# A change to a kernel

A Trainium2 kernel in raw Bass. Each change is traced through the code before it is run; then its result is given, and at the end why.

## The inputs

The reference program's inputs, by name, type and shape:

~~~text
x: float32 [32, 64, 1024]
cond_128: float32 [32, 128]
L0_cond_W0: float32 [128, 128]
L0_cond_b0: float32 [128]
L0_cond_W1: float32 [128, 128]
L0_cond_b1: float32 [128]
L0_cond_W2: float32 [128, 8]
L0_cond_b2: float32 [8]
L0_cond_weight: float32 [8, 64, 64, 1]
L0_cond_bias_k: float32 [8, 64]
L0_ffn_W_base: float32 [1024, 1024]
L0_ffn_gate_W: float32 [8, 1024]
L0_ffn_A: float32 [8, 8, 1024]
L0_ffn_B: float32 [8, 1024, 8]
~~~

## The kernel

This version passes the check below.

~~~python
import concourse.bass as bass
from concourse import mybir
from contextlib import ExitStack
F32 = mybir.dt.float32
F32R = mybir.dt.float32r
U32 = mybir.dt.uint32
I32 = mybir.dt.int32
ACT = mybir.ActivationFunctionType
ALU = mybir.AluOpType
AX = mybir.AxisListType
P = 128
BATCH, CH, D = 32, 64, 1024
TOK = BATCH * CH
TILES = TOK // P
PAIRS = TILES // 2
KC = D // P
K = 8
E, R = 8, 8
ER = E * R
SCALING = 2.0
HID = 128
GZ = E + ER
OG = P // K // 2
NG = CH // OG
REP = P // K
AGG_BANK = 2
G = 3
WIDTH = [364, 366, 366]
FIRST = [0, 364, 730]
NCOL = GZ + D
assert sum(WIDTH) == NCOL
SKIP = [GZ, 0, 0]
OUT0 = [0, WIDTH[0] - GZ, WIDTH[0] - GZ + WIDTH[1]]
OUTN = [WIDTH[0] - GZ, WIDTH[1], WIDTH[2]]
C_EMB, C_W0, C_W1, C_W2 = 0, 32, 160, 288
C_B0, C_B1, C_B2 = 296, 297, 298
C_MLP = 306
C_BK = 306
C_WL = C_BK + P
C_ALL = C_WL + NG * P
PC = 2
PIECES = G * KC // PC
PER_G = KC // PC
def build(nc, x, xt, wext, bt, small, out):
    x_t = x.rearrange("b c h -> (b c) h").rearrange("(t p) h -> t p h", p=P)
    out_t = out.rearrange("b c h -> (b c) h").rearrange("(t p) h -> t p h", p=P)
    with ExitStack() as ctx:
        def sb(name, shape, dt=F32):
            return ctx.enter_context(nc.sbuf_tensor(name, shape, dt))
        def ps(name):
            return ctx.enter_context(nc.psum_tensor(name, [P, 512], F32))
        def sem(name):
            return ctx.enter_context(nc.semaphore(name))
        w_raw = sb("w_raw", [P, KC * NCOL])
        w_hi = sb("w_hi", [P, KC * NCOL], F32R)
        w_lo = sb("w_lo", [P, KC * NCOL], F32R)
        fold = sb("fold", [P, PC * max(WIDTH)])
        w_part = sb("w_part", [P, NCOL])
        part_hi = sb("part_hi", [P, NCOL], F32R)
        part_lo = sb("part_lo", [P, NCOL], F32R)
        w_sum = sb("w_sum", [P, NCOL])
        b_hi = sb("b_hi", [P, D], F32R)
        b_lo = sb("b_lo", [P, D], F32R)
        xt_raw = sb("xt_raw", [P, 2, D])
        xt_hi = sb("xt_hi", [P, 2, D], F32R)
        xt_lo = sb("xt_lo", [P, 2, D], F32R)
        x_nat = sb("x_nat", [P, 2, D])
        z_hi = sb("z_hi", [P, NCOL], F32R)
        z_lo = sb("z_lo", [P, NCOL], F32R)
        out_sb = sb("out_sb", [P, 2, D])
        agg = sb("agg", [P, TILES, CH])
        blk_hi = sb("blk_hi", [P, 2, P], F32R)
        blk_lo = sb("blk_lo", [P, 2, P], F32R)
        bias = sb("bias", [P, TILES])
        par = sb("par", [P, C_ALL])
        act_g = sb("act_g", [P, 2, BATCH])
        ones = sb("ones", [1, BATCH])
        ones_r = sb("ones_r", [P, P], F32R)
        att_max = sb("att_max", [BATCH, 1])
        att_exp = sb("att_exp", [BATCH, K])
        att_sum = sb("att_sum", [BATCH, 1])
        att_inv = sb("att_inv", [BATCH, 1])
        att_rep = sb("att_rep", [BATCH, REP, K])
        att_t = sb("att_t", [P, BATCH])
        att_diag = sb("att_diag", [P, OG, TILES])
        ident32 = sb("ident32", [BATCH, BATCH])
        group_mask = sb("group_mask", [P, REP])
        ident = sb("ident", [P, P])
        ident_r = sb("ident_r", [P, P], F32R)
        expert_i = sb("expert_i", [P, E], I32)
        expert_no = sb("expert_no", [P, E])
        logits = sb("logits", [P, E])
        z_a = sb("z_a", [P, ER])
        top = sb("top", [P, 8])
        top_at = sb("top_at", [P, 8], U32)
        onehot = sb("onehot", [P, 2, E])
        ratio = sb("ratio", [P, 1])
        denom = sb("denom", [P, 1])
        weight = sb("weight", [P, 2])
        gate_a = sb("gate_a", [P, E])
        gate = sb("gate", [P, E])
        lora = sb("lora", [P, ER])
        lora_split = sb("lora_split", [P, 2, ER], F32R)
        lora_t = sb("lora_t", [P, P], F32R)
        z_ps = [ps(f"z_ps{g}") for g in range(G)]
        o_ps = [ps(f"o_ps{g}") for g in range(G)]
        t_ps = ps("t_ps")
        s_ps = ps("s_ps")
        mlp_loaded = sem("mlp_loaded")
        par_loaded = sem("par_loaded")
        bt_loaded = sem("bt_loaded")
        x0_loaded = [sem("x0_loaded_first"), sem("x0_loaded_second")]
        xt_loaded = [sem("xt_loaded_even"), sem("xt_loaded_odd")]
        xn_loaded = [sem("xn_loaded_even"), sem("xn_loaded_odd")]
        w_loaded = [sem(f"w_loaded{n}") for n in range(PIECES)]
        out_stored = [sem("out_stored_even"), sem("out_stored_odd")]
        consts = sem("consts")
        ones_ready = sem("ones_ready")
        zeros_ready = sem("zeros_ready")
        expert_ready = sem("expert_ready")
        ident_ready = sem("ident_ready")
        mlp_mm = sem("mlp_mm")
        mlp_g = sem("mlp_g")
        att_step = sem("att_step")
        att_exped = sem("att_exped")
        att_mm = sem("att_mm")
        diag_ready = sem("diag_ready")
        bias_mm = sem("bias_mm")
        bias_ready = sem("bias_ready")
        agg_mm = sem("agg_mm")
        agg_ready = sem("agg_ready")
        w0_hi_ready = sem("w0_hi_ready")
        w_hi_ready = sem("w_hi_ready")
        w_lo_ready = sem("w_lo_ready")
        fold_step = sem("fold_step")
        part_hi_ready = sem("part_hi_ready")
        part_lo_ready = sem("part_lo_ready")
        sum_mm = sem("sum_mm")
        sum_ready = sem("sum_ready")
        b_hi_ready = sem("b_hi_ready")
        b_lo_ready = sem("b_lo_ready")
        x_hi_ready = sem("x_hi_ready")
        x_lo_ready = sem("x_lo_ready")
        x0_hi_ready = sem("x0_hi_ready")
        x01_lo_ready = sem("x01_lo_ready")
        x_biased = sem("x_biased")
        z_done = sem("z_done")
        z_hi_ready = sem("z_hi_ready")
        z_lo_ready = sem("z_lo_ready")
        blk_hi_ready = sem("blk_hi_ready")
        blk_lo_ready = sem("blk_lo_ready")
        o_done = sem("o_done")
        gate_step = sem("gate_step")
        ratio_ready = sem("ratio_ready")
        lora_t_mm = sem("lora_t_mm")
        lora_t_ready = sem("lora_t_ready")
        main_done = sem("main_done")
        evacuated = sem("evacuated")
        GATE_STEPS = 13
        def w_cols(w, g, k):
            at = KC * FIRST[g] + k * WIDTH[g]
            return w[:, at:at + WIDTH[g]]
        def piece(w, n):
            g, q = n // PER_G, n % PER_G
            at = KC * FIRST[g] + q * PC * WIDTH[g]
            return w[:, at:at + PC * WIDTH[g]]
        def x_half(half):
            return slice(half * D // 2, (half + 1) * D // 2)
        def z_cols(z, g):
            return z[:, FIRST[g]:FIRST[g] + WIDTH[g]]
        block = ctx.enter_context(nc.Block())
        @block.sync
        def _(sp):
            def load_xt(t, parity):
                sp.dma_start(xt_raw[:, parity, :], xt[t]).then_inc(xt_loaded[parity], 16)
            def load_xn(t, parity):
                sp.dma_start(x_nat[:, parity, :], x_t[t]).then_inc(xn_loaded[parity], 16)
            sp.dma_start(par[:, 0:C_MLP], small[:, 0:C_MLP]).then_inc(mlp_loaded, 16)
            for n in range(PIECES):
                if n < 2:
                    cols = x_half(n)
                    sp.dma_start(xt_raw[:, 0, cols], xt[0][:, cols]).then_inc(x0_loaded[n], 16)
                sp.dma_start(piece(w_raw, n), piece(wext, n)).then_inc(w_loaded[n], 16)
                if n == PER_G - 1:
                    sp.dma_start(par[:, C_MLP:C_ALL], small[:, C_MLP:C_ALL]).then_inc(par_loaded, 16)
            load_xt(1, 1)
            for half in range(2):
                sp.dma_start(out_sb[half * ER:(half + 1) * ER, 0, :], bt).then_inc(bt_loaded, 16)
            load_xn(0, 0)
            load_xn(1, 1)
            for t in range(2):
                sp.wait_ge(x01_lo_ready, 2 * (t + 1))
                load_xt(t + 2, t)
            def step(j, parity, load_t=True, load=True):
                t = 2 * j + parity
                if load_t:
                    sp.wait_ge(x_lo_ready, t - 2)
                    load_xt(t + 1, 1 - parity)
                sp.wait_ge(evacuated, G * t)
                sp.dma_start(out_t[t - 1], out_sb[:, 1 - parity, :]).then_inc(out_stored[1 - parity], 16)
                if load:
                    load_xn(t + 1, 1 - parity)
            step(0, 1, load_t=False)
            step(1, 0, load_t=False)
            step(1, 1)
            with sp.Fori(2, PAIRS - 1) as j:
                step(j, 0)
                step(j, 1)
            step(PAIRS - 1, 0)
            step(PAIRS - 1, 1, load_t=False, load=False)
            for g in range(G):
                sp.wait_ge(evacuated, G * (TILES - 1) + g + 1)
                cols = slice(OUT0[g], OUT0[g] + OUTN[g])
                sp.dma_start(out_t[TILES - 1][:, cols], out_sb[:, 1, cols]).then_inc(out_stored[1], 16)
            sp.wait_ge(out_stored[0], PAIRS * 16)
            sp.wait_ge(out_stored[1], (PAIRS - 1 + G) * 16)
        @block.gpsimd
        def _(pool):
            nc.gpsimd.memset(ones[:, :], 1.0).then_inc(consts, 1)
            nc.gpsimd.memset(ones_r[:, :].bitcast(F32), 1.0).then_inc(ones_ready, 1)
            nc.gpsimd.memset(ident32[:, :], 0.0).then_inc(consts, 1)
            nc.gpsimd.memset(group_mask[:, :], 1.0).then_inc(consts, 1)
            nc.gpsimd.memset(ident[:, :], 0.0).then_inc(consts, 1)
            nc.gpsimd.memset(blk_hi[:, :, :].bitcast(U32), 0).then_inc(zeros_ready, 1)
            nc.gpsimd.memset(blk_lo[:, :, :].bitcast(U32), 0).then_inc(zeros_ready, 1)
            pool.wait_ge(consts, 4)
            nc.gpsimd.affine_select(out=ident32[:, :], in_=ident32[:, :], compare_op=ALU.not_equal, fill=1.0,
                                    base=0, pattern=[[-1, BATCH]], channel_multiplier=1).then_inc(consts, 1)
            nc.gpsimd.affine_select(out=group_mask[:, :], in_=group_mask[:, :], compare_op=ALU.is_ge, fill=0.0,
                                    base=0, pattern=[[-K, REP]], channel_multiplier=1).then_inc(consts, 1)
            pool.wait_ge(consts, 6)
            nc.gpsimd.affine_select(out=group_mask[:, :], in_=group_mask[:, :], compare_op=ALU.is_ge, fill=0.0,
                                    base=K - 1, pattern=[[K, REP]], channel_multiplier=-1).then_inc(consts, 1)
            nc.gpsimd.affine_select(out=ident[:, :], in_=ident[:, :], compare_op=ALU.not_equal, fill=1.0,
                                    base=0, pattern=[[-1, P]], channel_multiplier=1).then_inc(consts, 1)
            nc.gpsimd.iota(expert_i[:, :], pattern=[[1, E]], base=0, channel_multiplier=0).then_inc(consts, 1)
            pool.wait_ge(consts, 9)
            nc.gpsimd.tensor_copy(expert_no[:, :], expert_i[:, :]).then_inc(expert_ready, 1)
            def x_low(t, parity):
                pool.wait_ge(x_hi_ready, t)
                nc.gpsimd.tensor_tensor(xt_lo[:, parity, :], xt_raw[:, parity, :],
                                        xt_hi[:, parity, :].bitcast(F32), ALU.subtract).then_inc(x_lo_ready, 1)
            def fold_group(g):
                width = PC * WIDTH[g]
                n0 = PER_G * g
                pool.wait_ge(w_loaded[n0], 16)
                for q in range(1, PER_G):
                    pool.wait_ge(w_loaded[n0 + q], 16)
                    if q > 1:
                        pool.wait_ge(fold_step, n0 + q - 1)
                    nc.gpsimd.tensor_tensor(fold[:, 0:width], piece(w_raw, n0) if q == 1 else fold[:, 0:width],
                                            piece(w_raw, n0 + q), ALU.add).then_inc(fold_step, 1)
                pool.wait_ge(fold_step, n0 + PER_G - 1)
                nc.gpsimd.tensor_tensor(z_cols(w_part, g), fold[:, 0:WIDTH[g]], fold[:, WIDTH[g]:width],
                                        ALU.add).then_inc(fold_step, 1)
                pool.wait_ge(part_hi_ready, g + 1)
                nc.gpsimd.tensor_tensor(z_cols(part_lo, g), z_cols(w_part, g), z_cols(part_hi, g).bitcast(F32),
                                        ALU.subtract).then_inc(part_lo_ready, 1)
            for g in range(G):
                fold_group(g)
            with pool.Fori(1, PAIRS) as j:
                x_low(2 * j, 0)
                x_low(2 * j + 1, 1)
        @block.scalar
        def _(act):
            def x_high(j, parity, first=False):
                t = 2 * j + parity
                act.wait_ge(xt_loaded[parity], (j + parity) * 16)
                if not first:
                    act.wait_ge(z_done, G * (t - 1))
                nc.scalar.activation(xt_hi[:, parity, :], xt_raw[:, parity, :], ACT.Copy).then_inc(x_hi_ready, 1)
            def w_high(n):
                act.wait_ge(w_loaded[n], 16)
                nc.scalar.activation(piece(w_hi, n), piece(w_raw, n), ACT.Copy).then_inc(w_hi_ready, 1)
            def z_high(t, g, first=False):
                act.wait_ge(z_done, G * t + g + 1)
                if not first:
                    act.wait_ge(o_done, G * (t - 1) + g + 1)
                nc.scalar.activation(z_cols(z_hi, g), z_ps[g][:, 0:WIDTH[g]], ACT.Copy).then_inc(z_hi_ready, 1)
            def block_high(t, parity, first=False):
                if not first:
                    act.wait_ge(o_done, G * (t - 1))
                for s in range(2):
                    rows = slice(CH * s, CH * (s + 1))
                    nc.scalar.activation(blk_hi[rows, parity, rows],
                                         agg[rows, bass.ds(t, 1), :].rearrange("p t c -> p (t c)"),
                                         ACT.Copy).then_inc(blk_hi_ready, 1)
            def part_high(g):
                act.wait_ge(fold_step, PER_G * (g + 1))
                nc.scalar.activation(z_cols(part_hi, g), z_cols(w_part, g), ACT.Copy).then_inc(part_hi_ready, 1)
            def sum_copy(g):
                act.wait_ge(sum_mm, g + 1)
                nc.scalar.activation(z_cols(w_sum, g), s_ps[:, 0:WIDTH[g]], ACT.Copy).then_inc(sum_ready, 1)
            def step(j, parity, last=False):
                t = 2 * j + parity
                z_high(t - 1, 2)
                act.wait_ge(lora_t_mm, t)
                nc.scalar.activation(lora_t[:, :], t_ps[:, 0:P], ACT.Copy).then_inc(lora_t_ready, 1)
                if not last:
                    x_high(j + parity, 1 - parity)
                z_high(t, 0)
                block_high(t, parity)
                if last:
                    ratio_exp(t)
                    z_high(t, 1)
                else:
                    z_high(t, 1)
                    ratio_exp(t)
            def ratio_exp(t):
                act.wait_ge(gate_step, GATE_STEPS * t + 3)
                nc.scalar.activation(ratio[:, 0:1], top[:, 0:1], ACT.Exp, bias=top[:, 1:2],
                                     scale=-1.0).then_inc(ratio_ready, 1)
            nc.scalar.preload_act_table(ACT.Gelu)
            act.wait_ge(mlp_loaded, 16)
            for layer, at in ((0, C_B0), (1, C_B1)):
                act.wait_ge(mlp_mm, layer + 1)
                nc.scalar.activation(act_g[:, layer, :], s_ps[:, BATCH * layer:BATCH * (layer + 1)], ACT.Gelu,
                                     bias=par[:, at:at + 1]).then_inc(mlp_g, 1)
            nc.scalar.preload_act_table(ACT.Exp)
            w_high(1)
            act.wait_ge(att_step, 1)
            nc.scalar.activation(att_exp[:, :], s_ps[0:BATCH, 64:64 + K], ACT.Exp, bias=att_max[:, 0:1],
                                 accum_out=att_sum[:, 0:1]).then_inc(att_exped, 1)
            w_high(2)
            w_high(3)
            w_high(4)
            w_high(5)
            z_high(0, 0, first=True)
            for g in range(NG // AGG_BANK):
                act.wait_ge(agg_mm, g + 1)
                n = AGG_BANK * OG
                src = (o_ps + [t_ps])[g][:, 0:n * TILES].rearrange("p (o t) -> p t o", o=n)
                nc.scalar.activation(agg[:, :, n * g:n * (g + 1)], src, ACT.Copy).then_inc(agg_ready, 1)
                if g < PER_G - 2:
                    w_high(PER_G + g + 2)
                if g == 2:
                    part_high(0)
            act.wait_ge(zeros_ready, 2)
            act.wait_ge(agg_ready, NG // AGG_BANK)
            block_high(0, 0, first=True)
            for n in range(2 * PER_G, PIECES):
                w_high(n)
                if n == 2 * PER_G + 2:
                    z_high(0, 1, first=True)
            sum_copy(0)
            x_high(0, 1, first=True)
            act.wait_ge(consts, 8)
            nc.scalar.activation(ident_r[:, :], ident[:, :], ACT.Copy).then_inc(ident_ready, 1)
            ratio_exp(0)
            part_high(1)
            act.wait_ge(bt_loaded, 32)
            nc.scalar.activation(b_hi[:, :], out_sb[:, 0, :], ACT.Copy).then_inc(b_hi_ready, 1)
            z_high(0, 2, first=True)
            act.wait_ge(lora_t_mm, 1)
            nc.scalar.activation(lora_t[:, :], t_ps[:, 0:P], ACT.Copy).then_inc(lora_t_ready, 1)
            sum_copy(1)
            x_high(1, 0)
            block_high(1, 1, first=True)
            z_high(1, 0)
            part_high(2)
            z_high(1, 1)
            ratio_exp(1)
            sum_copy(2)
            with act.Fori(1, PAIRS - 1) as j:
                step(j, 0)
                step(j, 1)
            step(PAIRS - 1, 0)
            step(PAIRS - 1, 1, last=True)
            act.wait_ge(lora_t_mm, TILES)
            nc.scalar.activation(lora_t[:, :], t_ps[:, 0:P], ACT.Copy).then_inc(lora_t_ready, 1)
            z_high(TILES - 1, 2)
        @block.vector
        def _(dve):
            def x_low(t, half):
                cols = x_half(half)
                nc.vector.tensor_tensor(xt_lo[:, t, cols], xt_raw[:, t, cols],
                                        xt_hi[:, t, cols].bitcast(F32), ALU.subtract).then_inc(x01_lo_ready, 1)
            def w_low(n):
                dve.wait_ge(w0_hi_ready if n == 0 else w_hi_ready, max(n, 1))
                nc.vector.tensor_tensor(piece(w_lo, n), piece(w_raw, n), piece(w_hi, n).bitcast(F32),
                                        ALU.subtract).then_inc(w_lo_ready, 1)
            def z_low(t, g):
                dve.wait_ge(z_hi_ready, G * t + g + 1)
                nc.vector.tensor_tensor(z_cols(z_lo, g), z_ps[g][:, 0:WIDTH[g]], z_cols(z_hi, g).bitcast(F32),
                                        ALU.subtract).then_inc(z_lo_ready, 1)
            def block_low(t, parity):
                dve.wait_ge(blk_hi_ready, 2 * t + 2)
                for s in range(2):
                    rows = slice(CH * s, CH * (s + 1))
                    nc.vector.tensor_tensor(blk_lo[rows, parity, rows],
                                            agg[rows, bass.ds(t, 1), :].rearrange("p t c -> p (t c)"),
                                            blk_hi[rows, parity, rows].bitcast(F32),
                                            ALU.subtract).then_inc(blk_lo_ready, 1)
            def x_bias(j, parity, cols=slice(0, D)):
                t = 2 * j + parity
                dve.wait_ge(xn_loaded[parity], (j + 1) * 16)
                nc.vector.scalar_tensor_tensor(x_nat[:, parity, cols], w_sum[:, GZ + cols.start:GZ + cols.stop],
                                               bias[:, bass.ds(t, 1)], x_nat[:, parity, cols],
                                               ALU.mult, ALU.add).then_inc(x_biased, 1)
            def gating(t):
                base = GATE_STEPS * t
                dve.wait_ge(o_done, G * t + 1)
                nc.vector.scalar_tensor_tensor(logits[:, :], w_sum[:, 0:E], bias[:, bass.ds(t, 1)],
                                               o_ps[0][:, 0:E], ALU.mult, ALU.add).then_inc(gate_step, 1)
                dve.wait_ge(gate_step, base + 1)
                nc.vector.scalar_tensor_tensor(z_a[:, :], w_sum[:, E:GZ], bias[:, bass.ds(t, 1)],
                                               o_ps[0][:, E:GZ], ALU.mult, ALU.add).then_inc(gate_step, 1)
                nc.vector.max(top[:, :], logits[:, :]).then_inc(gate_step, 1)
                dve.wait_ge(ratio_ready, t + 1)
                nc.vector.tensor_scalar(denom[:, :], ratio[:, :], 1.0, 1.0 / SCALING,
                                        ALU.add, ALU.mult).then_inc(gate_step, 1)
                nc.vector.max_index(top_at[:, :], top[:, :], logits[:, :]).then_inc(gate_step, 1)
                dve.wait_ge(gate_step, base + 4)
                nc.vector.reciprocal(weight[:, 0:1], denom[:, :]).then_inc(gate_step, 1)
                dve.wait_ge(gate_step, base + 5)
                nc.vector.tensor_tensor(onehot[:, :, :], expert_no[:, None, :].to_broadcast([P, 2, E]),
                                        top_at[:, 0:2, None].to_broadcast([P, 2, E]),
                                        ALU.is_equal).then_inc(gate_step, 1)
                dve.wait_ge(gate_step, base + 6)
                nc.vector.tensor_tensor(weight[:, 1:2], weight[:, 0:1], ratio[:, :],
                                        ALU.mult).then_inc(gate_step, 1)
                dve.wait_ge(gate_step, base + 7)
                nc.vector.tensor_scalar(gate_a[:, :], onehot[:, 0, :], weight[:, 0:1], None,
                                        ALU.mult).then_inc(gate_step, 1)
                dve.wait_ge(gate_step, base + 9)
                nc.vector.scalar_tensor_tensor(gate[:, :], onehot[:, 1, :], weight[:, 1:2], gate_a[:, :],
                                               ALU.mult, ALU.add).then_inc(gate_step, 1)
                dve.wait_ge(gate_step, base + 10)
                nc.vector.tensor_tensor(lora[:, :].rearrange("p (e r) -> p e r", r=R),
                                        z_a[:, :].rearrange("p (e r) -> p e r", r=R),
                                        gate[:, :, None].to_broadcast([P, E, R]),
                                        ALU.mult).then_inc(gate_step, 1)
                dve.wait_ge(gate_step, base + 11)
                nc.vector.tensor_copy(lora_split[:, 0, :], lora[:, :]).then_inc(gate_step, 1)
                dve.wait_ge(gate_step, base + 12)
                nc.vector.tensor_tensor(lora_split[:, 1, :], lora[:, :], lora_split[:, 0, :].bitcast(F32),
                                        ALU.subtract).then_inc(gate_step, 1)
            def add_out(j, parity, first=False, groups=range(G)):
                t = 2 * j + parity
                dve.wait_ge(x_biased, t + G)
                if not first:
                    dve.wait_ge(out_stored[parity], j * 16)
                for g in groups:
                    cols = slice(OUT0[g], OUT0[g] + OUTN[g])
                    dve.wait_ge(main_done, G * t + g + 1)
                    nc.vector.tensor_tensor(out_sb[:, parity, cols], o_ps[g][:, SKIP[g]:SKIP[g] + OUTN[g]],
                                            x_nat[:, parity, cols], ALU.add).then_inc(evacuated, 1)
            def step(j, parity, early=False, last=False):
                t = 2 * j + parity
                z_low(t - 1, 2)
                x_bias(j, parity)
                z_low(t, 0)
                block_low(t, parity)
                add_out(j - 1 + parity, 1 - parity, first=early)
                if last:
                    gating(t)
                    z_low(t, 1)
                else:
                    z_low(t, 1)
                    gating(t)
            def x0_high(half):
                cols = x_half(half)
                dve.wait_ge(x0_loaded[half], 16)
                nc.vector.tensor_copy(xt_hi[:, 0, cols], xt_raw[:, 0, cols]).then_inc(x0_hi_ready, 1)
                dve.wait_ge(x0_hi_ready, half + 1)
            x0_high(0)
            x_low(0, 0)
            dve.wait_ge(w_loaded[0], 16)
            nc.vector.tensor_copy(piece(w_hi, 0), piece(w_raw, 0)).then_inc(w0_hi_ready, 1)
            w_low(0)
            dve.wait_ge(mlp_mm, 3)
            nc.vector.tensor_reduce(att_max[:, 0:1], s_ps[0:BATCH, 64:64 + K], AX.X, ALU.max,
                                    negate=True).then_inc(att_step, 1)
            x0_high(1)
            x_low(0, 1)
            w_low(1)
            dve.wait_ge(att_exped, 1)
            nc.vector.reciprocal(att_inv[:, :], att_sum[:, :]).then_inc(att_step, 1)
            dve.wait_ge(att_step, 2)
            nc.vector.tensor_scalar(att_rep[:, :, :], att_exp[:, None, :].to_broadcast([BATCH, REP, K]),
                                    att_inv[:, 0:1], None, ALU.mult).then_inc(att_step, 1)
            w_low(2)
            w_low(3)
            dve.wait_ge(att_mm, 1)
            nc.vector.tensor_copy(att_t[:, :], s_ps[:, 96:96 + BATCH]).then_inc(att_step, 1)
            dve.wait_ge(att_step, 4)
            dve.wait_ge(consts, 7)
            for s in range(2):
                rows = slice(CH * s, CH * (s + 1))
                att_s = att_t[rows, :].rearrange("p (t s) -> p t s", s=2)[:, :, s]
                nc.vector.tensor_tensor(att_diag[rows, :, :],
                                        group_mask[rows, OG * s:OG * (s + 1), None].to_broadcast([CH, OG, TILES]),
                                        att_s[:, None, :].to_broadcast([CH, OG, TILES]),
                                        ALU.mult).then_inc(diag_ready, 1)
            w_low(PER_G)
            dve.wait_ge(bias_mm, 1)
            for s in range(2):
                rows = slice(CH * s, CH * (s + 1))
                src = s_ps[rows, 128:128 + BATCH].rearrange("p (t s) -> p t s", s=2)[:, :, s]
                nc.vector.tensor_copy(bias[rows, :], src).then_inc(bias_ready, 1)
            z_low(0, 0)
            for n in range(PER_G + 1, 2 * PER_G):
                w_low(n)
            block_low(0, 0)
            for n in range(2 * PER_G, PIECES):
                w_low(n)
                if n == 2 * PER_G + 2:
                    z_low(0, 1)
            dve.wait_ge(x_hi_ready, 1)
            x_low(1, 0)
            x_low(1, 1)
            dve.wait_ge(expert_ready, 1)
            dve.wait_ge(bias_ready, 2)
            dve.wait_ge(sum_ready, 1)
            gating(0)
            dve.wait_ge(b_hi_ready, 1)
            nc.vector.tensor_tensor(b_lo[:, :], out_sb[:, 0, :], b_hi[:, :].bitcast(F32),
                                    ALU.subtract).then_inc(b_lo_ready, 1)
            def first_tile_out(g):
                cols = slice(OUT0[g], OUT0[g] + OUTN[g])
                dve.wait_ge(sum_ready, g + 1)
                x_bias(0, 0, cols)
                dve.wait_ge(x_biased, g + 1)
                dve.wait_ge(main_done, g + 1)
                nc.vector.tensor_tensor(out_sb[:, 0, cols], o_ps[g][:, SKIP[g]:SKIP[g] + OUTN[g]],
                                        x_nat[:, 0, cols], ALU.add).then_inc(evacuated, 1)
            z_low(0, 2)
            block_low(1, 1)
            z_low(1, 0)
            first_tile_out(0)
            first_tile_out(1)
            z_low(1, 1)
            gating(1)
            first_tile_out(2)
            x_bias(0, 1)
            step(1, 0, early=True)
            step(1, 1)
            with dve.Fori(2, PAIRS - 1) as j:
                step(j, 0)
                step(j, 1)
            step(PAIRS - 1, 0)
            step(PAIRS - 1, 1, last=True)
            add_out(PAIRS - 1, 1, groups=range(1))
            z_low(TILES - 1, G - 1)
            add_out(PAIRS - 1, 1, groups=range(1, G - 1))
            cols = slice(OUT0[G - 1], D)
            dve.wait_ge(o_done, G * TILES)
            nc.vector.tensor_tensor(out_sb[:, 1, cols], o_ps[G - 1][:, 0:WIDTH[G - 1]], x_nat[:, 1, cols],
                                    ALU.add).then_inc(evacuated, 1)
        @block.tensor
        def _(pe):
            def z_group(t, parity, g, chunks=range(KC), by_piece=False, bank_free=False):
                if not bank_free:
                    pe.wait_ge(z_lo_ready, G * (t - 1) + g + 1)
                for k in chunks:
                    if by_piece and k % PC == 0:
                        pe.wait_ge(w_lo_ready, PER_G * g + k // PC + 1)
                    hi = xt_hi[:, parity, k * P:(k + 1) * P]
                    lo = xt_lo[:, parity, k * P:(k + 1) * P]
                    dst = z_ps[g][:, 0:WIDTH[g]]
                    nc.tensor.matmul(dst, hi, w_cols(w_hi, g, k), start=(k == 0), stop=False)
                    nc.tensor.matmul(dst, hi, w_cols(w_lo, g, k), start=False, stop=False)
                    last = nc.tensor.matmul(dst, lo, w_cols(w_hi, g, k), start=False, stop=(k == KC - 1))
                if k == KC - 1:
                    last.then_inc(z_done, 1)
            def o_group(t, parity, g, bank_free=False, start=True):
                pe.wait_ge(z_hi_ready, G * t + g + 1)
                if g == 0:
                    pe.wait_ge(blk_lo_ready, 2 * (t + 1))
                if not bank_free:
                    pe.wait_ge(evacuated, G * (t - 1) + g + 1)
                dst = o_ps[g][:, 0:WIDTH[g]]
                nc.tensor.matmul(dst, blk_hi[:, parity, :], z_cols(z_hi, g), start=start, stop=False,
                                 skip_group_check=True)
                nc.tensor.matmul(dst, blk_lo[:, parity, :], z_cols(z_hi, g), start=False, stop=False,
                                 skip_group_check=True)
                pe.wait_ge(z_lo_ready, G * t + g + 1)
                nc.tensor.matmul(dst, blk_hi[:, parity, :], z_cols(z_lo, g), start=False, stop=not start,
                                 skip_group_check=True).then_inc(o_done, 1)
            def lora_groups(t, groups=range(G)):
                pe.wait_ge(lora_t_ready, t + 1)
                for g in groups:
                    cols = slice(OUT0[g], OUT0[g] + OUTN[g])
                    dst = o_ps[g][:, SKIP[g]:SKIP[g] + OUTN[g]]
                    nc.tensor.matmul(dst, lora_t[:, :], b_hi[:, cols], start=False, stop=False,
                                     skip_group_check=True)
                    nc.tensor.matmul(dst, lora_t[:, :], b_lo[:, cols], start=False, stop=True,
                                     skip_group_check=True).then_inc(main_done, 1)
            def transpose_lora(t):
                pe.wait_ge(gate_step, GATE_STEPS * (t + 1))
                nc.tensor.matmul(t_ps[:, 0:P], lora_split[:, :, :].rearrange("p a c -> p (a c)"), ident_r[:, :],
                                 start=True, stop=True).then_inc(lora_t_mm, 1)
            def step(j, parity):
                t = 2 * j + parity
                pe.wait_ge(x_lo_ready, t - 1)
                z_group(t, parity, 0)
                o_group(t - 1, 1 - parity, 2)
                lora_groups(t - 1)
                z_group(t, parity, 1)
                o_group(t, parity, 0)
                z_group(t, parity, 2)
                o_group(t, parity, 1)
                transpose_lora(t)
            def row_sums(g):
                if g > 0:
                    pe.wait_ge(sum_ready, g)
                pe.wait_ge(part_lo_ready, g + 1)
                nc.tensor.matmul(s_ps[:, 0:WIDTH[g]], ones_r[:, :], z_cols(part_hi, g), start=True, stop=False)
                nc.tensor.matmul(s_ps[:, 0:WIDTH[g]], ones_r[:, :], z_cols(part_lo, g),
                                 start=False, stop=True).then_inc(sum_mm, 1)
            def warm(n):
                for _ in range(n):
                    nc.tensor.matmul(t_ps[:, :], ones_r[:, :], ones_r[:, None, :].to_broadcast([P, 4, P]),
                                     start=True, stop=True)
            pe.wait_ge(ones_ready, 1)
            warm(5)
            pe.wait_ge(mlp_loaded, 16)
            nc.tensor.matmul(s_ps[:, 0:BATCH], par[:, C_W0:C_W0 + HID], par[:, C_EMB:C_EMB + BATCH],
                             start=True, stop=True).then_inc(mlp_mm, 1)
            warm(1)
            pe.wait_ge(mlp_g, 1)
            nc.tensor.matmul(s_ps[:, BATCH:2 * BATCH], par[:, C_W1:C_W1 + HID], act_g[:, 0, :],
                             start=True, stop=True).then_inc(mlp_mm, 1)
            warm(2)
            pe.wait_ge(mlp_g, 2)
            pe.wait_ge(consts, 1)
            nc.tensor.matmul(s_ps[0:BATCH, 64:64 + K], act_g[:, 1, :], par[:, C_W2:C_W2 + K],
                             start=True, stop=False)
            nc.tensor.matmul(s_ps[0:BATCH, 64:64 + K], ones[:, :], par[0:1, C_B2:C_B2 + K],
                             start=False, stop=True).then_inc(mlp_mm, 1)
            warm(1)
            pe.wait_ge(x01_lo_ready, 1)
            z_group(0, 0, 0, chunks=range(PC + 1), by_piece=True, bank_free=True)
            pe.wait_ge(att_step, 3)
            pe.wait_ge(consts, 5)
            nc.tensor.matmul(s_ps[:, 96:96 + BATCH], att_rep[:, :, :].rearrange("b o k -> b (o k)"),
                             ident32[:, :], start=True, stop=True).then_inc(att_mm, 1)
            z_group(0, 0, 0, chunks=range(PC + 1, KC // 2), by_piece=True, bank_free=True)
            pe.wait_ge(x01_lo_ready, 2)
            z_group(0, 0, 0, chunks=range(KC // 2, KC), by_piece=True, bank_free=True)
            pe.wait_ge(att_step, 4)
            pe.wait_ge(par_loaded, 16)
            nc.tensor.matmul(s_ps[:, 128:128 + BATCH], par[0:K, C_BK:C_BK + P], att_t[0:K, :],
                             start=True, stop=True).then_inc(bias_mm, 1)
            pe.wait_ge(diag_ready, 2)
            for g in range(NG):
                bank = (o_ps + [t_ps])[g // AGG_BANK]
                at = g % AGG_BANK * OG * TILES
                mm = nc.tensor.matmul(bank[:, at:at + OG * TILES], par[:, C_WL + P * g:C_WL + P * (g + 1)],
                                      att_diag[:, :, :].rearrange("p o t -> p (o t)"), start=True, stop=True)
                if g % AGG_BANK == AGG_BANK - 1:
                    mm.then_inc(agg_mm, 1)
            z_group(0, 0, 1, by_piece=True, bank_free=True)
            pe.wait_ge(bias_ready, 2)
            row_sums(0)
            pe.wait_ge(agg_ready, NG // AGG_BANK)
            o_group(0, 0, 0, bank_free=True)
            z_group(0, 0, 2, by_piece=True, bank_free=True)
            o_group(0, 0, 1, bank_free=True)
            pe.wait_ge(x01_lo_ready, 4)
            z_group(1, 1, 0, chunks=range(KC - 2))
            pe.wait_ge(ident_ready, 1)
            transpose_lora(0)
            row_sums(1)
            z_group(1, 1, 0, chunks=range(KC - 2, KC), bank_free=True)
            o_group(0, 0, 2, bank_free=True)
            pe.wait_ge(b_lo_ready, 1)
            lora_groups(0)
            z_group(1, 1, 1)
            o_group(1, 1, 0)
            z_group(1, 1, 2, chunks=range(KC // 2))
            row_sums(2)
            z_group(1, 1, 2, chunks=range(KC // 2, KC), bank_free=True)
            o_group(1, 1, 1)
            transpose_lora(1)
            with pe.Fori(1, PAIRS - 1) as j:
                step(j, 0)
                step(j, 1)
            step(PAIRS - 1, 0)
            t = TILES - 1
            pe.wait_ge(x_lo_ready, t - 1)
            z_group(t, 1, 0)
            o_group(t - 1, 0, 2)
            lora_groups(t - 1)
            z_group(t, 1, 1, chunks=range(KC // 2))
            o_group(t, 1, 0)
            z_group(t, 1, 1, chunks=range(KC // 2, KC), bank_free=True)
            z_group(t, 1, 2, chunks=range(KC // 2))
            o_group(t, 1, 1)
            transpose_lora(t)
            z_group(t, 1, 2, chunks=range(KC // 2, KC), bank_free=True)
            lora_groups(t, groups=range(G - 1))
            pe.wait_ge(evacuated, G * t)
            dst = o_ps[G - 1][:, 0:WIDTH[G - 1]]
            nc.tensor.matmul(dst, lora_t[:, :], b_hi[:, OUT0[G - 1]:D], start=True, stop=False,
                             skip_group_check=True)
            nc.tensor.matmul(dst, lora_t[:, :], b_lo[:, OUT0[G - 1]:D], start=False, stop=False,
                             skip_group_check=True)
            o_group(t, 1, G - 1, start=False)
def kernel(**inputs):
    import numpy as np
    import concourse.bacc as bacc
    from concourse import mybir as mb
    from concourse.bass_utils import run_bass_kernel_spmd
    a = {k: np.asarray(v) for k, v in inputs.items()}
    wt = np.concatenate([a["L0_ffn_gate_W"], a["L0_ffn_A"].reshape(ER, D), a["L0_ffn_W_base"]], axis=0).T
    wt = wt.reshape(KC, P, NCOL).transpose(1, 0, 2)
    wext = np.concatenate([wt[:, :, f:f + n].reshape(P, KC * n) for f, n in zip(FIRST, WIDTH)], axis=1)
    bt = a["L0_ffn_B"].transpose(0, 2, 1).reshape(ER, D)
    small = np.zeros((P, C_ALL), np.float32)
    small[:, C_EMB:C_EMB + BATCH] = a["cond_128"].T
    small[:, C_W0:C_W0 + HID] = a["L0_cond_W0"]
    small[:, C_W1:C_W1 + HID] = a["L0_cond_W1"]
    small[:, C_W2:C_W2 + K] = a["L0_cond_W2"]
    small[:, C_B0] = a["L0_cond_b0"]
    small[:, C_B1] = a["L0_cond_b1"]
    small[0, C_B2:C_B2 + K] = a["L0_cond_b2"]
    for s in range(2):
        small[0:K, C_BK + CH * s:C_BK + CH * (s + 1)] = a["L0_cond_bias_k"]
    wl = a["L0_cond_weight"].reshape(K, NG, OG, CH).transpose(2, 0, 1, 3).reshape(CH, NG, CH)
    for s in range(2):
        view = small[CH * s:CH * (s + 1), C_WL:C_ALL]
        for g in range(NG):
            view[:, P * g + CH * s:P * g + CH * (s + 1)] = wl[:, g]
    xt = a["x"].reshape(TILES, P, KC, P).transpose(0, 3, 2, 1).reshape(TILES, P, D)
    nc = bacc.Bacc("TRN2", target_bir_lowering=False, num_devices=1)
    arrays = {"x_in": a["x"], "xt_in": xt, "wext_in": wext, "bt_in": bt, "small_in": small}
    arrays = {k: np.ascontiguousarray(v) for k, v in arrays.items()}
    aps = [nc.dram_tensor(k, v.shape, mb.dt.from_np(v.dtype), kind="ExternalInput").ap() for k, v in arrays.items()]
    out = nc.dram_tensor("out_0", (BATCH, CH, D), mb.dt.float32, kind="ExternalOutput").ap()
    build(nc, *aps, out)
    r = run_bass_kernel_spmd(nc, [arrays], core_ids=[0])
    return r.results[0]["out_0"]
~~~

## The check

Each version is built for the chip and then run in the instruction-level simulator with its race detector on. The run must end, and the outputs must be finite and agree with the reference within bounds. A version can fail by a data race, a semaphore race, a deadlock, NaN or inf, wrong values, a read of memory that it has not written, or a refusal by the build. The simulator fills memory that was never written with NaN and refuses most reads of bytes that still belong to an earlier tile. The race detector takes semaphore waits and drains, with what follows from them, as order. Queue order serves between TensorE's matmuls and transposes, except in the row-tile case below; on another engine it does not order a compute instruction's write after an earlier compute instruction's read, whatever the distance. It also counts as data races, when nothing orders them, two engines on one PSUM bank and 32-partition quadrant, reads included; two matmuls from different row tiles of one tiling mode into one bank and quadrant; and two Pool instructions in which different Q7 cores both read or both write the same 16 partitions, the cores being counted from each operand's start partition. A wait on an engine's compute instruction covers its earlier compute instructions. Most reads of SBUF or PSUM bytes last written under another tensor's name are refused, padding included.

## Change 1, to the kernel above

~~~diff
--- before.py
+++ after.py
@@ -24,6 +24,7 @@
 NG = CH // OG
 REP = P // K
 AGG_BANK = 2
+GS = 160
 G = 3
 WIDTH = [364, 366, 366]
 FIRST = [0, 364, 730]
@@ -55,6 +56,7 @@
         w_hi = sb("w_hi", [P, KC * NCOL], F32R)
         w_lo = sb("w_lo", [P, KC * NCOL], F32R)
         fold = sb("fold", [P, PC * max(WIDTH)])
+        g_part = sb("g_part", [P, GZ])
         w_part = sb("w_part", [P, NCOL])
         part_hi = sb("part_hi", [P, NCOL], F32R)
         part_lo = sb("part_lo", [P, NCOL], F32R)
@@ -76,6 +78,7 @@
         act_g = sb("act_g", [P, 2, BATCH])
         ones = sb("ones", [1, BATCH])
         ones_r = sb("ones_r", [P, P], F32R)
+        ones_32 = sb("ones_32", [P, P])
         att_max = sb("att_max", [BATCH, 1])
         att_exp = sb("att_exp", [BATCH, K])
         att_sum = sb("att_sum", [BATCH, 1])
@@ -116,6 +119,7 @@
         out_stored = [sem("out_stored_even"), sem("out_stored_odd")]
         consts = sem("consts")
         ones_ready = sem("ones_ready")
+        ones32_ready = sem("ones32_ready")
         zeros_ready = sem("zeros_ready")
         expert_ready = sem("expert_ready")
         ident_ready = sem("ident_ready")
@@ -132,6 +136,10 @@
         w0_hi_ready = sem("w0_hi_ready")
         w_hi_ready = sem("w_hi_ready")
         w_lo_ready = sem("w_lo_ready")
+        g_part_ready = sem("g_part_ready")
+        g_sum_mm = sem("g_sum_mm")
+        g_sum_ready = sem("g_sum_ready")
+        late_biased = sem("late_biased")
         fold_step = sem("fold_step")
         part_hi_ready = sem("part_hi_ready")
         part_lo_ready = sem("part_lo_ready")
@@ -191,17 +199,21 @@
             for t in range(2):
                 sp.wait_ge(x01_lo_ready, 2 * (t + 1))
                 load_xt(t + 2, t)
-            def step(j, parity, load_t=True, load=True):
+            def step(j, parity, load_t=True, load=True, keep=False):
                 t = 2 * j + parity
                 if load_t:
                     sp.wait_ge(x_lo_ready, t - 2)
                     load_xt(t + 1, 1 - parity)
                 sp.wait_ge(evacuated, G * t)
-                sp.dma_start(out_t[t - 1], out_sb[:, 1 - parity, :]).then_inc(out_stored[1 - parity], 16)
+                if not keep:
+                    sp.dma_start(out_t[t - 1], out_sb[:, 1 - parity, :]).then_inc(out_stored[1 - parity], 16)
                 if load:
                     load_xn(t + 1, 1 - parity)
-            step(0, 1, load_t=False)
-            step(1, 0, load_t=False)
+            step(0, 1, load_t=False, keep=True)
+            step(1, 0, load_t=False, keep=True)
+            for t in range(2):
+                sp.wait_ge(late_biased, t + 1)
+                sp.dma_start(out_t[t], out_sb[:, t, :]).then_inc(out_stored[t], 16)
             step(1, 1)
             with sp.Fori(2, PAIRS - 1) as j:
                 step(j, 0)
@@ -221,6 +233,7 @@
             nc.gpsimd.memset(ident32[:, :], 0.0).then_inc(consts, 1)
             nc.gpsimd.memset(group_mask[:, :], 1.0).then_inc(consts, 1)
             nc.gpsimd.memset(ident[:, :], 0.0).then_inc(consts, 1)
+            nc.gpsimd.memset(ones_32[:, :], 1.0).then_inc(ones32_ready, 1)
             nc.gpsimd.memset(blk_hi[:, :, :].bitcast(U32), 0).then_inc(zeros_ready, 1)
             nc.gpsimd.memset(blk_lo[:, :, :].bitcast(U32), 0).then_inc(zeros_ready, 1)
             pool.wait_ge(consts, 4)
@@ -256,9 +269,13 @@
                 pool.wait_ge(part_hi_ready, g + 1)
                 nc.gpsimd.tensor_tensor(z_cols(part_lo, g), z_cols(w_part, g), z_cols(part_hi, g).bitcast(F32),
                                         ALU.subtract).then_inc(part_lo_ready, 1)
-            for g in range(G):
-                fold_group(g)
-            with pool.Fori(1, PAIRS) as j:
+            pool.wait_ge(w_lo_ready, PIECES)
+            fold_group(0)
+            x_low(2, 0)
+            fold_group(1)
+            x_low(3, 1)
+            fold_group(2)
+            with pool.Fori(2, PAIRS) as j:
                 x_low(2 * j, 0)
                 x_low(2 * j + 1, 1)
         @block.scalar
@@ -290,16 +307,21 @@
                 nc.scalar.activation(z_cols(part_hi, g), z_cols(w_part, g), ACT.Copy).then_inc(part_hi_ready, 1)
             def sum_copy(g):
                 act.wait_ge(sum_mm, g + 1)
-                nc.scalar.activation(z_cols(w_sum, g), s_ps[:, 0:WIDTH[g]], ACT.Copy).then_inc(sum_ready, 1)
-            def step(j, parity, last=False):
+                nc.scalar.activation(w_sum[:, FIRST[g] + SKIP[g]:FIRST[g] + WIDTH[g]], s_ps[:, SKIP[g]:WIDTH[g]],
+                                     ACT.Copy).then_inc(sum_ready, 1)
+            def step(j, parity, last=False, sums=False):
                 t = 2 * j + parity
                 z_high(t - 1, 2)
                 act.wait_ge(lora_t_mm, t)
                 nc.scalar.activation(lora_t[:, :], t_ps[:, 0:P], ACT.Copy).then_inc(lora_t_ready, 1)
+                if sums:
+                    sum_copy(1)
                 if not last:
                     x_high(j + parity, 1 - parity)
                 z_high(t, 0)
                 block_high(t, parity)
+                if sums:
+                    part_high(2)
                 if last:
                     ratio_exp(t)
                     z_high(t, 1)
@@ -333,8 +355,6 @@
                 nc.scalar.activation(agg[:, :, n * g:n * (g + 1)], src, ACT.Copy).then_inc(agg_ready, 1)
                 if g < PER_G - 2:
                     w_high(PER_G + g + 2)
-                if g == 2:
-                    part_high(0)
             act.wait_ge(zeros_ready, 2)
             act.wait_ge(agg_ready, NG // AGG_BANK)
             block_high(0, 0, first=True)
@@ -342,26 +362,29 @@
                 w_high(n)
                 if n == 2 * PER_G + 2:
                     z_high(0, 1, first=True)
-            sum_copy(0)
+            act.wait_ge(g_sum_mm, 1)
+            nc.scalar.activation(w_sum[:, 0:GZ], s_ps[:, GS:GS + GZ], ACT.Copy).then_inc(g_sum_ready, 1)
             x_high(0, 1, first=True)
             act.wait_ge(consts, 8)
             nc.scalar.activation(ident_r[:, :], ident[:, :], ACT.Copy).then_inc(ident_ready, 1)
             ratio_exp(0)
-            part_high(1)
             act.wait_ge(bt_loaded, 32)
             nc.scalar.activation(b_hi[:, :], out_sb[:, 0, :], ACT.Copy).then_inc(b_hi_ready, 1)
             z_high(0, 2, first=True)
             act.wait_ge(lora_t_mm, 1)
             nc.scalar.activation(lora_t[:, :], t_ps[:, 0:P], ACT.Copy).then_inc(lora_t_ready, 1)
-            sum_copy(1)
             x_high(1, 0)
             block_high(1, 1, first=True)
             z_high(1, 0)
-            part_high(2)
+            part_high(0)
             z_high(1, 1)
+            sum_copy(0)
             ratio_exp(1)
+            part_high(1)
+            step(1, 0, sums=True)
             sum_copy(2)
-            with act.Fori(1, PAIRS - 1) as j:
+            step(1, 1)
+            with act.Fori(2, PAIRS - 1) as j:
                 step(j, 0)
                 step(j, 1)
             step(PAIRS - 1, 0)
@@ -435,9 +458,12 @@
                 dve.wait_ge(gate_step, base + 12)
                 nc.vector.tensor_tensor(lora_split[:, 1, :], lora[:, :], lora_split[:, 0, :].bitcast(F32),
                                         ALU.subtract).then_inc(gate_step, 1)
-            def add_out(j, parity, first=False, groups=range(G)):
+            def add_out(j, parity, first=False, groups=range(G), early=False):
                 t = 2 * j + parity
-                dve.wait_ge(x_biased, t + G)
+                if early:
+                    dve.wait_ge(xn_loaded[parity], 16)
+                else:
+                    dve.wait_ge(x_biased, t - 1)
                 if not first:
                     dve.wait_ge(out_stored[parity], j * 16)
                 for g in groups:
@@ -445,14 +471,26 @@
                     dve.wait_ge(main_done, G * t + g + 1)
                     nc.vector.tensor_tensor(out_sb[:, parity, cols], o_ps[g][:, SKIP[g]:SKIP[g] + OUTN[g]],
                                             x_nat[:, parity, cols], ALU.add).then_inc(evacuated, 1)
+            def late_bias(t):
+                nc.vector.scalar_tensor_tensor(out_sb[:, t, :], w_sum[:, GZ:NCOL], bias[:, t:t + 1], out_sb[:, t, :],
+                                               ALU.mult, ALU.add).then_inc(late_biased, 1)
             def step(j, parity, early=False, last=False):
                 t = 2 * j + parity
                 z_low(t - 1, 2)
-                x_bias(j, parity)
+                if not early:
+                    x_bias(j, parity)
                 z_low(t, 0)
                 block_low(t, parity)
-                add_out(j - 1 + parity, 1 - parity, first=early)
-                if last:
+                add_out(j - 1 + parity, 1 - parity, first=early, early=early)
+                if early:
+                    z_low(t, 1)
+                    gating(t)
+                    dve.wait_ge(sum_ready, G)
+                    late_bias(0)
+                    dve.wait_ge(evacuated, 2 * G)
+                    late_bias(1)
+                    x_bias(j, parity)
+                elif last:
                     gating(t)
                     z_low(t, 1)
                 else:
@@ -492,6 +530,9 @@
                                         group_mask[rows, OG * s:OG * (s + 1), None].to_broadcast([CH, OG, TILES]),
                                         att_s[:, None, :].to_broadcast([CH, OG, TILES]),
                                         ALU.mult).then_inc(diag_ready, 1)
+            nc.vector.tensor_reduce(g_part[:, :],
+                                    w_raw[:, 0:KC * WIDTH[0]].rearrange("p (k c) -> p c k", k=KC)[:, 0:GZ, :],
+                                    AX.X, ALU.add).then_inc(g_part_ready, 1)
             w_low(PER_G)
             dve.wait_ge(bias_mm, 1)
             for s in range(2):
@@ -511,28 +552,25 @@
             x_low(1, 1)
             dve.wait_ge(expert_ready, 1)
             dve.wait_ge(bias_ready, 2)
-            dve.wait_ge(sum_ready, 1)
+            dve.wait_ge(g_sum_ready, 1)
             gating(0)
             dve.wait_ge(b_hi_ready, 1)
             nc.vector.tensor_tensor(b_lo[:, :], out_sb[:, 0, :], b_hi[:, :].bitcast(F32),
                                     ALU.subtract).then_inc(b_lo_ready, 1)
             def first_tile_out(g):
                 cols = slice(OUT0[g], OUT0[g] + OUTN[g])
-                dve.wait_ge(sum_ready, g + 1)
-                x_bias(0, 0, cols)
-                dve.wait_ge(x_biased, g + 1)
                 dve.wait_ge(main_done, g + 1)
                 nc.vector.tensor_tensor(out_sb[:, 0, cols], o_ps[g][:, SKIP[g]:SKIP[g] + OUTN[g]],
                                         x_nat[:, 0, cols], ALU.add).then_inc(evacuated, 1)
             z_low(0, 2)
             block_low(1, 1)
             z_low(1, 0)
+            dve.wait_ge(xn_loaded[0], 16)
             first_tile_out(0)
             first_tile_out(1)
             z_low(1, 1)
             gating(1)
             first_tile_out(2)
-            x_bias(0, 1)
             step(1, 0, early=True)
             step(1, 1)
             with dve.Fori(2, PAIRS - 1) as j:
@@ -590,7 +628,14 @@
                 pe.wait_ge(gate_step, GATE_STEPS * (t + 1))
                 nc.tensor.matmul(t_ps[:, 0:P], lora_split[:, :, :].rearrange("p a c -> p (a c)"), ident_r[:, :],
                                  start=True, stop=True).then_inc(lora_t_mm, 1)
-            def step(j, parity):
+            def row_sums(g):
+                if g > 0:
+                    pe.wait_ge(sum_ready, g)
+                pe.wait_ge(part_lo_ready, g + 1)
+                nc.tensor.matmul(s_ps[:, 0:WIDTH[g]], ones_r[:, :], z_cols(part_hi, g), start=True, stop=False)
+                nc.tensor.matmul(s_ps[:, 0:WIDTH[g]], ones_r[:, :], z_cols(part_lo, g),
+                                 start=False, stop=True).then_inc(sum_mm, 1)
+            def step(j, parity, sums=False):
                 t = 2 * j + parity
                 pe.wait_ge(x_lo_ready, t - 1)
                 z_group(t, parity, 0)
@@ -599,15 +644,10 @@
                 z_group(t, parity, 1)
                 o_group(t, parity, 0)
                 z_group(t, parity, 2)
+                if sums:
+                    row_sums(2)
                 o_group(t, parity, 1)
                 transpose_lora(t)
-            def row_sums(g):
-                if g > 0:
-                    pe.wait_ge(sum_ready, g)
-                pe.wait_ge(part_lo_ready, g + 1)
-                nc.tensor.matmul(s_ps[:, 0:WIDTH[g]], ones_r[:, :], z_cols(part_hi, g), start=True, stop=False)
-                nc.tensor.matmul(s_ps[:, 0:WIDTH[g]], ones_r[:, :], z_cols(part_lo, g),
-                                 start=False, stop=True).then_inc(sum_mm, 1)
             def warm(n):
                 for _ in range(n):
                     nc.tensor.matmul(t_ps[:, :], ones_r[:, :], ones_r[:, None, :].to_broadcast([P, 4, P]),
@@ -652,7 +692,9 @@
                     mm.then_inc(agg_mm, 1)
             z_group(0, 0, 1, by_piece=True, bank_free=True)
             pe.wait_ge(bias_ready, 2)
-            row_sums(0)
+            pe.wait_ge(ones32_ready, 1)
+            pe.wait_ge(g_part_ready, 1)
+            nc.tensor.matmul(s_ps[:, GS:GS + GZ], ones_32[:, :], g_part[:, :], start=True, stop=True).then_inc(g_sum_mm, 1)
             pe.wait_ge(agg_ready, NG // AGG_BANK)
             o_group(0, 0, 0, bank_free=True)
             z_group(0, 0, 2, by_piece=True, bank_free=True)
@@ -661,7 +703,6 @@
             z_group(1, 1, 0, chunks=range(KC - 2))
             pe.wait_ge(ident_ready, 1)
             transpose_lora(0)
-            row_sums(1)
             z_group(1, 1, 0, chunks=range(KC - 2, KC), bank_free=True)
             o_group(0, 0, 2, bank_free=True)
             pe.wait_ge(b_lo_ready, 1)
@@ -669,11 +710,16 @@
             z_group(1, 1, 1)
             o_group(1, 1, 0)
             z_group(1, 1, 2, chunks=range(KC // 2))
-            row_sums(2)
+            pe.wait_ge(bias_ready, 2)
+            pe.wait_ge(g_sum_ready, 1)
+            row_sums(0)
             z_group(1, 1, 2, chunks=range(KC // 2, KC), bank_free=True)
             o_group(1, 1, 1)
             transpose_lora(1)
-            with pe.Fori(1, PAIRS - 1) as j:
+            row_sums(1)
+            step(1, 0, sums=True)
+            step(1, 1)
+            with pe.Fori(2, PAIRS - 1) as j:
                 step(j, 0)
                 step(j, 1)
             step(PAIRS - 1, 0)
~~~

### Trace

1. The hunks in order.
 - Constants: `GS = 160`, a column offset in `s_ps`.
 - Buffers and semaphores: `g_part` [P,72] and `ones_32` [P,128], both F32; `ones32_ready`, `g_part_ready`, `g_sum_mm`, `g_sum_ready`, `late_biased`.
 - SP: the stores of tiles 0 and 1 leave the first two steps (`keep=True`) and follow `late_biased`.
 - Pool: memset of `ones_32`; a wait on `w_lo_ready`; folds interleaved with `x_low(2,0)` and `x_low(3,1)`; loop from 2.
 - ACT: `sum_copy` skips the 72 gate columns; a new copy fills `w_sum[:,0:72]`; `part_high`/`sum_copy` move later; pair 1 is peeled.
 - DVE: `x_biased` target becomes `t - 1`; `late_bias`; a reduce into `g_part`; `first_tile_out` loses its bias; `x_bias(0,1)` goes.
 - PE: fp32 matmul into `s_ps[:,160:232]`; `row_sums` moved; pair 1 peeled.

2. Space. The addition is 288 + 512 = 800 bytes per partition. The total is about 201,600 bytes: three weight arrays 105,216, x arrays 32,768, the rest about 63,600. The usable size the Trainium skill gives for SBUF, about 208 KiB, is 212,992, so some 11 KiB remain. It closes.

3. Who fills what `g_part` reads? The reduce reads `w_raw[:, 0:2912]`, pieces 0 to 3. DVE itself waited `w_loaded[0]`. `w_low(3)` waited `w_hi_ready` 3, and ACT's `w_high(1..3)` each waited their piece. The reduce follows on DVE, so all four loads are ordered before it. The view `p (k c) -> p c k`, cut to c < 72, has shape [P,72,8] with k innermost, matching the layout at `k * WIDTH[0] + c`. X removes k; the result is fp32 [P,72].

4. The new matmul: F32 stationary [128,128], F32 moving [128,72], output columns 160 to 231 of a 512-column bank. The kernel already runs F32 matmuls on `par`. PE waits `ones32_ready` and `g_part_ready`, so both operands are written. Bank `s_ps`: DVE's last read is the bias copy, covered by `pe.wait_ge(bias_ready, 2)`; ACT's `att_exp` read precedes it through `att_exped` to DVE. `start=True` clears bits over the bank, but nothing there is still accumulating. ACT reads after `g_sum_mm` 1.

5. Later use of the same bank: `row_sums(0)` waits `g_sum_ready` 1; `row_sums(1)` waits `sum_ready` 1 and `row_sums(2)` waits 2, each after the previous ACT copy. `sum_copy(0)` reads `s_ps[:,72:364]` into `w_sum[:,72:364]`; groups 1 and 2 fill 364:730 and 730:1096. Does `sum_copy(0)` race with gating on `w_sum[:,0:72]`? The bytes are disjoint. Gating has `dve.wait_ge(g_sum_ready, 1)`. No conflict.

6. Pool. `w_lo_ready` reaches 12 from DVE's `w_low(0..11)`; those need ACT's `w_high`, no longer behind `part_high(0)`. `expert_ready` and the zero memsets precede the wait. Group 0 makes `fold_step` 1 to 4; ACT's `part_high(0)` waits 4. The next group's first write to `fold` follows Pool's own wait on `part_hi_ready` g+1, which follows ACT's wait on `fold_step` 4(g+1), so the previous read is finished. `x_low(2,0)` waits `x_hi_ready` 2; ACT's `x_high(1,0)` had waited `z_done` 3, so tile 0's reads of `xt_lo` parity 0 are done. `x_low(3,1)` waits 3, from `x_high(1,1)`, which waits `z_done` 6.

7. Is there a cycle around the moved sums?
 - ACT after `z_high(1,0)`: `part_high(0)`, `z_high(1,1)`, `sum_copy(0)`, `ratio_exp(1)`, `part_high(1)`.
 - `sum_copy(0)` needs PE's `row_sums(0)`, which follows half of `z_group(1,1,2)` and needs `part_lo_ready` 1, reachable after `part_high(0)`. Before it, `o_group(1,1,0)` needs `evacuated` 1, given by `first_tile_out(0)` ahead of `gating(1)`.
 - `gating(1)` needs `ratio_exp(1)`, then PE transposes and runs `row_sums(1)`, which needs `part_lo_ready` 2. Pool reaches that after `x_low(2,0)` and `part_high(1)`; neither waits on that PE point. No cycle.

8. Peeled step(1,0), t = 2. ACT: `z_high(1,2)`, `lora_t` at `lora_t_mm` 2, `sum_copy(1)` at `sum_mm` 2 (already issued by PE ahead of its step), `x_high(1,1)`, `z_high(2,0)`, `block_high`, `part_high(2)`. The last waits `fold_step` 12; Pool reaches it after `x_low(3,1)`, freed by the earlier `x_high(1,1)`. PE's `row_sums(2)` then has `sum_ready` 2 and `part_lo_ready` 3. `ratio_exp(2)` needs the third gate step, hence `o_done` 7 from `o_group(2,0,0)`, which needs `evacuated` 4 from the first group of tile 1's `add_out`. That stands before `gating(2)`. After the step ACT takes `sum_copy(2)` at `sum_mm` 3. It closes.

9. Is `late_bias(0)` ordered after the three `first_tile_out` writes it reads back? The Trainium skill warns that VectorE's drain does not make a same-engine read-after-write safe. The only adjacent wait is `sum_ready` 3. However, `gating(2)` waited `o_done` 7; PE's earlier `o_group(1,1,2)` waited `evacuated` 3. That covers all three writes. `late_bias(1)` has `evacuated` 6 directly. `sum_ready` 3 covers `w_sum[:,72:]`, also for every later `x_bias`.

10. `out_sb` parity 0 first holds `bt`. DVE's write in `first_tile_out` follows its own read for `b_lo`; `main_done` 1 comes after PE's wait on `b_lo_ready`, so the write-after-read is ordered, and `b_hi_ready` orders ACT's read.

11. `x_nat`. `first_tile_out` waits `xn_loaded[0]` 16; the next load on that semaphore is issued after `evacuated` 3. `add_out(0,1)` waits `xn_loaded[1]` 16; the next load follows `evacuated` 6. No later load can satisfy either wait early. `x_bias(1,0)` waits 32, and `load_xn(2,0)` precedes SP's wait on `late_biased`.

12. Counts. `x_biased` now receives tiles 2 to 15: 14 in all. `add_out` for t = 2 needs 1, t = 3 needs 2, t = 15 needs 14; each is the count after that tile's own update. `out_stored[0]` gets eight stores; `out_stored[1]` gets seven whole stores plus three pieces, 160. `add_out` for t = 2 waits `out_stored[0]` 16, the tile 0 store; t = 3 waits `out_stored[1]` 16.

13. Could SP's wait on `late_biased` starve others? `load_xt(4,0)` now follows it, and ACT's step(1,1) needs that load. `late_bias` needs `ratio_exp(2)` and `sum_copy(2)`, both ahead of step(1,1) on ACT. It closes. ACT and PE loops run j = 2 to 6, as SP and DVE already do; on ACT and PE a middle trip j = 4 keeps its old counts, and Pool's loop runs tiles 4 to 15.

14. Values: tiles 0 and 1 receive o + x first, then `w_sum * bias`, before the store; gating still adds its bias through `w_sum[:,0:72]`, now a full fp32 sum. The algebra is unchanged.

15. Forecast. No fault was found. The riskiest new access is `late_bias(0)` reading back `out_sb[:,0,:]` without an adjacent wait on `evacuated`; it is closed by `pe.wait_ge(evacuated, G * (t - 1) + g + 1)` in `o_group(1,1,2)`, followed by the `o_done` wait in `gating(2)`. A pass is expected.

Verdict before the run: it passes the check (chance of passing: 91 in 100).

### Result

The version passed the check. It also gave the right result on a Trainium2 chip.

## Why change 1 passed

A near version failed with a data race:

~~~text
PsumBankConflict: PSUM bank conflict (core 0): DVE READ(s_ps) and the earlier PE WRITE(s_ps) both use PSUM bank 7, partitions 0-31, and nothing orders them: the earlier instruction is PE instruction #48 and engine DVE is only synchronized with PE instructions through #39.
Prior Instruction I-1123 :  PE Matmult wait:S[g_part_ready]>=1 out=[dt.float32@s_ps_set+160:[[512, 128], [1, 72]]] in=[dt.float32@g_part_set:[[72, 128], [1, 72]], dt.float32@ones_32_set:[[128, 128], [1, 128]]] start_tensor_calc=True stop_tensor_calc=True tile_size=(128, 128) tile_position=(0, 0)  update:S[g_sum_mm]++1
[cut]
~~~

From that version to this one:

~~~diff
--- before.py
+++ after.py
@@ -271,7 +271,10 @@
                                         ALU.subtract).then_inc(part_lo_ready, 1)
             pool.wait_ge(w_lo_ready, PIECES)
-            for g in range(G):
-                fold_group(g)
-            with pool.Fori(1, PAIRS) as j:
+            fold_group(0)
+            x_low(2, 0)
+            fold_group(1)
+            x_low(3, 1)
+            fold_group(2)
+            with pool.Fori(2, PAIRS) as j:
                 x_low(2 * j, 0)
                 x_low(2 * j + 1, 1)
@@ -688,8 +691,9 @@
                 if g % AGG_BANK == AGG_BANK - 1:
                     mm.then_inc(agg_mm, 1)
+            z_group(0, 0, 1, by_piece=True, bank_free=True)
+            pe.wait_ge(bias_ready, 2)
             pe.wait_ge(ones32_ready, 1)
             pe.wait_ge(g_part_ready, 1)
             nc.tensor.matmul(s_ps[:, GS:GS + GZ], ones_32[:, :], g_part[:, :], start=True, stop=True).then_inc(g_sum_mm, 1)
-            z_group(0, 0, 1, by_piece=True, bank_free=True)
             pe.wait_ge(agg_ready, NG // AGG_BANK)
             o_group(0, 0, 0, bank_free=True)
~~~

The easiest place to break is the new fp32 matmul into `s_ps[:, GS:GS + GZ]`. DVE still reads columns 128 to 159 of the same bank in `nc.vector.tensor_copy(bias[rows, :], src)`, while the matmul writes columns 160 to 231. Disjoint columns do not help: the Trainium skill's PSUM page says two engines on one bank and 32-partition quadrant collide, and the message applies that rule.

`g_part_ready` does not order the pair. DVE issues the reduce that increments it before `dve.wait_ge(bias_mm, 1)` and the two bias copies. In the version that passed, two things ahead of the matmul order it. `pe.wait_ge(bias_ready, 2)` is met only when both copies are done. The `w_lo_ready` waits for 6 to 8 inside `z_group(0, 0, 1, by_piece=True, ...)` do the same, because DVE issues `w_low(5)` to `w_low(7)` after the copies and a wait on an engine's compute instruction covers its earlier compute instructions.

The near version issued the matmul with neither ahead of it. Its message names a DVE READ of `s_ps` against PE instruction #48, the matmul waiting on `g_part_ready`, in bank 7, partitions 0-31. Counting PE's matmuls from 1, the matmul that increments `bias_mm` is #39, the eight `agg_mm` matmuls are #40 to #47, and the new one is #48. DVE knows PE through #39 only after its wait on `bias_mm`, so the read is the first bias copy, the only DVE read of `s_ps` after that wait that touches those partitions. The corrected lines put `z_group(0, 0, 1, ...)` and the `bias_ready` wait before the matmul; each orders the pair by itself by the checker's rule, and the wait is the one that names the copies. Neither was run alone, and the Pool lines that also differ do not touch `s_ps`.

The trace in hindsight. Step 4 decided it: it names the bias copy as DVE's last read of the bank and `pe.wait_ge(bias_ready, 2)` as its cover, the exact wait the near version lacked before the matmul. Recounted and holding: about 201,600 bytes, `fold_step` 4 per group, 14 `x_biased` increments, and 160 on `out_stored[1]`. Step 15 ranked `late_bias(0)` as the riskiest access; its indirect order through `evacuated` 3 and `o_done` 7 holds. No step rests on left-out lines.

To carry over. When a matmul is added to a PSUM bank that another engine still reads, check that its waits cover the last such read in that bank and quadrant, whatever the columns; a semaphore incremented by an earlier instruction of the reading engine does not.
